# A change to a kernel

A Trainium2 kernel in raw Bass. Each change is traced through the code before it is run; then its result is given, and at the end why.

## The inputs

From the reference program:

~~~python
kernel_name = 'mk_flamingo_gated_d1_seqx_r4_2bcc33'
~~~

The reference program's inputs, by name, type and shape:

~~~text
x: float32 [8, 256, 512]
ctx_2048: float32 [8, 256, 512]
mask_Bx1x2048_fk1: float32 [8, 1, 512]
g_xattn: float32 [1]
g_ffn: float32 [1]
L0_xattn_Wq: float32 [256, 256]
L0_xattn_bq: float32 [256]
L0_xattn_Wk: float32 [256, 256]
L0_xattn_bk: float32 [256]
L0_xattn_Wv: float32 [256, 256]
L0_xattn_bv: float32 [256]
L0_ffn_Wr: float32 [32, 512]
L0_ffn_U: float32 [32, 512, 16]
L0_ffn_V: float32 [32, 16, 512]
L0_ffn_attr: float32 [32, 32]
L0_ffn_Wa: float32 [1, 32]
~~~

## The kernel

This version passes the check below. Parts that the changes do not touch are left out, as marked.

~~~python
import concourse.bass as bass
from concourse import mybir
from contextlib import ExitStack
F32 = mybir.dt.float32
F32R = mybir.dt.float32r
ALU = mybir.AluOpType
ACT = mybir.ActivationFunctionType
AX_X = mybir.AxisListType.X
B, C, T = 8, 256, 512
D = 16
HG = 4
NG = 4
NT = T // 128
NC = C // 128
UNITS = HG * NT
E_, R = 32, 16
WU_COLS = E_ + E_ * R
FHALF = WU_COLS // 2
S0 = (FHALF - E_) // R
NEG = -1000000.0
EPS = 1e-5
LOAD_DMAS = 6
SENT = -3.0e38
PICK = 3.0e38
def build(nc, x, ctx_, mask, mask_cols, g_x, g_f, wqT, wkT, wvT, bq, bk, bv, wu, v2, attr, wa, out):
    with ExitStack() as st_:
        def sb(name, shape, dt=F32):
            return st_.enter_context(nc.sbuf_tensor(name, shape, dt))
        def sem(name):
            return st_.enter_context(nc.semaphore(name))
        def scratch(name, shape):
            return nc.dram_tensor(name, shape, F32, kind="Internal").ap()
        q_parts = scratch("q_parts", (B * NC * 2 * 128, T))
        k_parts = scratch("k_parts", (B * NC * 3 * 128, T))
        q_mask_rows = scratch("q_mask_rows", (B * 4, T))
        k_mask_rows = scratch("k_mask_rows", (B * 4, T))
# ... lines 37 to 64 left out
        mask_bc = sb("mask_bc", [128, T])
        qf, kf = sb("qf", [128, T]), sb("kf", [128, T])
        q_hi, q_lo = sb("q_hi", [128, T], F32R), sb("q_lo", [128, T], F32R)
        k_hi, k_lo = sb("k_hi", [128, T], F32R), sb("k_lo", [128, T], F32R)
        qa = sb("qa", [128, NG, HG, T], F32R)
        ka = sb("ka", [128, NG, HG, T], F32R)
# ... lines 71 to 123 left out
        m8q_hi, m8q_lo, m8k_hi, m8k_lo = hT_hi[0:B], hT_lo[0:B], zT_hi[0:B], zT_lo[0:B]
        def bank(name):
            return st_.enter_context(nc.psum_tensor(name, [128, 512], F32))
# ... lines 127 to 133 left out
        zeroed_v, zeroed_p = sem("zeroed_v"), sem("zeroed_p")
# ... lines 135 to 142 left out
        wq_split, wk_split, wv_split, wu_split, v2_split = (
            sem(n) for n in ("wq_split", "wk_split", "wv_split", "wu_split", "v2_split"))
        mask_rows_stored = sem("mask_rows_stored")
        x_loaded = sem("x_loaded")
        ctx_loaded = sem("ctx_loaded")
        mask_loaded = sem("mask_loaded")
        parts_stored = sem("parts_stored")
        slot_loaded = [sem(f"slot_loaded{g}") for g in range(NG)]
        max_stored = sem("max_stored")
        max_loaded = [sem(f"max_loaded{g}") for g in range(NG)]
        xres_loaded = sem("xres_loaded")
        y_stored = sem("y_stored")
        q_proj, k_proj, v_proj = sem("q_proj"), sem("k_proj"), sem("v_proj")
# ... lines 156 to 164 left out
        q_biased, k_biased, q_hi_done, k_hi_done = (
            sem(n) for n in ("q_biased", "k_biased", "q_hi_done", "k_hi_done"))
# ... lines 167 to 178 left out
        q_masked, k_masked, q_split, k_split = (
            sem(n) for n in ("q_masked", "k_masked", "q_split", "k_split"))
        sm_ready, v_ready = sem("sm_ready"), sem("v_ready")
        def wait(eng, s, value):
            if isinstance(value, int) and value <= 0:
                return
            eng.wait_ge(s, value)
        idle = {}
        def wait_apart(eng, place, *waits):
            for s, value in waits:
                wait(eng, s, value)
            eng.memset(carrier[0:1, place:place + 1], 0.0)
        def low_part(eng, lo, full, hi, done):
            eng.tensor_tensor(lo, full, hi.bitcast(F32), ALU.subtract).then_inc(done, 1)
        def before(b, g):
            return (b, g - 1) if g else (b - 1, NG - 1)
        def ahead(b, g):
            return (b, g + 2) if g < 2 else (b + 1, g - 2)
        MAX_BANKS = [v % 3 for v in range(NG * UNITS - 1)] + [1]
        def max_bank_of(g, u):
            return max_bank[MAX_BANKS[g * UNITS + u]]
        def max_bank_age(g, u):
            v = g * UNITS + u
            return next(n for n in range(1, NG * UNITS) if MAX_BANKS[v - n] == MAX_BANKS[v])
        MAX_SHARE = ((1, 1, 1, 1, 2), (1, 1, 1, 1, 0), (1, 1, 1, 1, 1), (1, 1, 1, 1, 1),
                     (1, 1, 1, 1, 0), (1, 1, 1, 1, 1), (0, 1, 0, 0, 0), (1, 0, 0, 1, 0))
        assert sum(map(sum, MAX_SHARE)) == 2 * UNITS
        def max_share(b, g, s, i):
            places = [n for step in MAX_SHARE for n in step]
            place = (g % 2 * NT + s) * 5 + i
            first = sum(places[:place])
            for p in range(first, first + places[place]):
                yield *ahead(b, g // 2 * 2 + p // UNITS), p % UNITS
        def batches(eng, body, peeled=1):
            for b in range(peeled):
                body(b, b == 0, False, True)
            with eng.Fori(peeled, B - 2) as b:
                body(b, False, False, True)
            body(B - 2, False, False, False)
            body(B - 1, False, True, False)
        block = st_.enter_context(nc.Block())
        @block.sync
        def _(sp):
            def load_x(b):
                wait(sp, xn_split, b * 2)
                rows = x[bass.ds(b * C, C), :]
                sp.dma_start(x_sb[:], rows.rearrange("(c p) t -> p c t", p=128)).then_inc(x_loaded, 16)
            def load_ctx(b):
                wait(sp, ctx_split, b * 2)
                rows = ctx_[bass.ds(b * C, C), :]
                sp.dma_start(ctx_sb[:], rows.rearrange("(c p) t -> p c t", p=128))\
                  .then_inc(ctx_loaded, 16)
            def load_mask(b):
                wait(sp, q_masked, b * 2)
                wait(sp, k_masked, b * 2)
                row = mask[bass.ds(b, 1)].rearrange("b o t -> (b o t)").partition_broadcast(128)
                sp.dma_start(mask_bc[:], row).then_inc(mask_loaded, 16)
            def load_xres(h):
                wait(sp, xp_done, h)
                sp.dma_start(x_res[:], x[bass.ds(h * 128, 128), :]).then_inc(xres_loaded, 16)
            def store_k(b, ct):
                wait(sp, k_split, b * 2 + (ct + 1))
                rows = k_parts[bass.ds((b * NC + ct) * 384, 384), :].rearrange("(r p) t -> p r t", p=128)
                twice = k_hi[:].bitcast(F32).unsqueeze(1).to_broadcast([128, 2, T])
                sp.dma_start(rows[:, 0::2], twice).then_inc(parts_stored, 16)
                sp.dma_start(rows[:, 1], k_lo[:].bitcast(F32)).then_inc(parts_stored, 16)
            def store_q(b, ct):
                wait(sp, q_split, b * 2 + (ct + 1))
                rows = q_parts[bass.ds((b * NC + ct) * 256, 256), :].rearrange("(r p) t -> p r t", p=128)
                sp.dma_start(rows[:, 0], q_hi[:].bitcast(F32)).then_inc(parts_stored, 16)
                sp.dma_start(rows[:, 1], q_lo[:].bitcast(F32)).then_inc(parts_stored, 16)
            def load_slot(b, g):
                wait(sp, parts_stored, b * 128 + (g // 2 + 1) * 64)
                wait(sp, exp_logits, (b * NG + (g + 1 - NG)) * UNITS)
                if isinstance(b, int) and b == 0:
                    wait(sp, zeroed_v, g + 1)
                    wait(sp, zeroed_p, g + 1)
                for side, src, parts, starts in ((qa, q_parts, 2, (0, 0)), (ka, k_parts, 3, (0, 1))):
                    rows = src[bass.ds((b * NC + g // 2) * (parts * 128), parts * 128), :]\
                        .rearrange("(k h) t -> k h t", h=8)
                    heads = slice(g % 2 * HG, g % 2 * HG + HG)
                    for n, start in enumerate(starts):
                        sp.dma_start(side[n * 32:(n + 1) * 32, g].bitcast(F32),
                                     rows[start * D:start * D + 32, heads]).then_inc(slot_loaded[g], 16)
                for side, src in ((qa, q_mask_rows), (ka, k_mask_rows)):
                    rows = src[bass.ds(b * 4, 4), :].unsqueeze(1).to_broadcast([4, HG, T])
                    sp.dma_start(side[64:68, g].bitcast(F32), rows).then_inc(slot_loaded[g], 16)
            def max_to_rows(b, g):
                G = b * NG + g
                wait(sp, max_T_copied, G + 1)
                rows = max_rows[bass.ds(G * 32, 32), :]
                sp.dma_start(rows, neg_max_T[:].bitcast(F32)).then_inc(max_stored, 16)
                wait(sp, max_stored, (G + 1) * 16)
                sp.dma_start(qa[96:98, g].bitcast(F32),
                             rows.rearrange("(h j tt) t -> h j (tt t)", h=2, j=HG)).then_inc(max_loaded[g], 16)
            def store_y(h):
                wait(sp, y_done, h + 1)
                sp.dma_start(out[bass.ds(h * 128, 128), :], y[:]).then_inc(y_stored, 16)
            def load_weights(full, src, done):
                sp.dma_start(full, src.rearrange("(c p) o -> p c o", p=128)).then_inc(done, 16)
            load_x(0)
            load_ctx(0)
# ... lines 281 to 288 left out
            for dst, src in ((mcols[:], mask_cols), (gates[:, 0:1], g_x.partition_broadcast(128)),
                             (gates[:, 1:2], g_f.partition_broadcast(128)),
                             (attr_sb, attr.rearrange("s a -> (s a)").partition_broadcast(128)),
                             (wa_sb[:], wa.rearrange("o a -> (o a)").partition_broadcast(128))):
                sp.dma_start(dst, src).then_inc(small_consts, 16)
            load_weights(wu_sb, wu, wu_loaded)
            wait(sp, mask_step, 6)
            for r in range(4):
                sp.dma_start(q_mask_rows.rearrange("(b r) t -> b r t", r=4)[:, r, :],
                             (m8q_hi, m8q_lo)[r % 2].bitcast(F32)).then_inc(mask_rows_stored, 16)
                sp.dma_start(k_mask_rows.rearrange("(b r) t -> b r t", r=4)[:, r, :],
                             (m8k_hi, m8k_lo, m8k_lo, m8k_hi)[r].bitcast(F32)).then_inc(mask_rows_stored, 16)
            store_k(0, 0)
            store_q(0, 0)
            wait(sp, mask_rows_stored, 128)
            load_slot(0, 0)
            load_slot(0, 1)
            wait(sp, wq_split, 1)
            wait(sp, wk_split, 1)
            wait(sp, wv_split, 1)
            for k in range(NT):
                sp.dma_start(v2_sb[k], v2[k * 128:(k + 1) * 128, :]).then_inc(v2_loaded, 16)
# ... lines 311 to 318 left out
            max_to_rows(0, 0)
            def body(b, first, last, inputs_left):
                if not first:
                    load_slot(b, 3)
# ... lines 323 to 343 left out
                    store_q(b + 1, 1)
                    load_slot(b + 1, 2)
                    max_to_rows(b + 1, 0)
                if inputs_left:
                    load_mask(b + 2)
            batches(sp, body)
            store_y(B * 2 - 2)
            load_xres(B * 2 - 1)
            store_y(B * 2 - 1)
            sp.wait_ge(y_stored, B * NC * 16)
        @block.gpsimd
        def _(pool):
            idle[pool] = pool.alloc_register("pool_idle")
            pool.reg_mov(idle[pool], 0)
            for g in (0, 1):
                pool.memset(qa[64:96, g].bitcast(F32), 0.0).then_inc(zeroed_p, 1)
            pool.wait_ge(zeroed_p, 2)
            pool.memset(minus_half[:], -0.5).then_inc(ident_ready, 1)
# ... lines 362 to 368 left out
            def ln_x(b):
                wait(pool, mv_done, b * 2 + 2)
                wait(pool, xn_done, b * 2)
                pool.tensor_tensor(var_eps[:], mv[:, :, 1], eps_sb[:], ALU.add).then_inc(ln_step, 1)
                pool.tensor_tensor(neg_mean[:], mv[:, :, 0], minus_one[:], ALU.mult).then_inc(ln_step, 1)
                pool.wait_ge(ln_step, b * 4 + 2)
                pool.tensor_tensor(rstd[:], var_eps[:], minus_half[:], ALU.pow).then_inc(ln_step, 1)
                pool.wait_ge(ln_step, b * 4 + 3)
                pool.tensor_tensor(shift[:], neg_mean[:], rstd[:], ALU.mult).then_inc(ln_step, 1)
            def ln_xp(h):
                wait(pool, mv2_done, h + 1)
                wait(pool, h_done, h)
                pool.tensor_tensor(var_eps2[:], mv2[:, 1:2], eps_sb[:, 0:1], ALU.add).then_inc(ln2_step, 1)
                pool.tensor_tensor(neg_mean2[:], mv2[:, 0:1], minus_one[:, 0:1], ALU.mult).then_inc(ln2_step, 1)
                pool.wait_ge(ln2_step, h * 4 + 2)
                pool.tensor_tensor(rstd2[:], var_eps2[:], minus_half[:, 0:1], ALU.pow).then_inc(ln2_step, 1)
                pool.wait_ge(ln2_step, h * 4 + 3)
                pool.tensor_tensor(shift2[:], neg_mean2[:], rstd2[:], ALU.mult).then_inc(ln2_step, 1)
            def split_xn(b):
                wait(pool, q_proj, b * 2)
                for ct in range(NC):
                    pool.wait_ge(xn_hi_done, b * 2 + (ct + 1))
                    low_part(pool, xn_lo[:, ct], x_sb[:, ct], xn_hi[:, ct], xn_split)
            def split_ctx(b):
                for c in range(NC):
                    pool.wait_ge(ctx_hi_done, b * 2 + (c + 1))
                    low_part(pool, ctx_lo[:, c], ctx_sb[:, c], ctx_hi[:, c], ctx_split)
            def mask_q(b, ct):
                pool.wait_ge(q_biased, b * 2 + (ct + 1))
                pool.wait_ge(mask_loaded, b * 16 + 16)
                pool.tensor_tensor(qf[:], qf[:], mask_bc[:], ALU.mult).then_inc(q_masked, 1)
            def mask_k(b, ct):
                pool.wait_ge(k_biased, b * 2 + (ct + 1))
                pool.wait_ge(mask_loaded, b * 16 + 16)
                pool.tensor_tensor(kf[:], kf[:], mask_bc[:], ALU.mult).then_inc(k_masked, 1)
            def split_q(b, ct):
                pool.wait_ge(q_hi_done, b * 2 + (ct + 1))
                low_part(pool, q_lo[:], qf[:], q_hi[:], q_split)
            def split_k(b, ct):
                pool.wait_ge(k_hi_done, b * 2 + (ct + 1))
                low_part(pool, k_lo[:], kf[:], k_hi[:], k_split)
            def mask_columns(b):
                wait(pool, v_ready, b * NG)
                pool.tensor_tensor(carrier[0:1, 7:8], minus_half[0:1, 0:1], minus_half[0:1, 0:1], ALU.mult)
                pool.tensor_tensor(sm_cols[:], mcols[:, bass.ds(b * NT, NT)], ones[:], ALU.mult).then_inc(sm_ready, 1)
            def place_v(b, g):
                pool.wait_ge(v_biased_done, b * 2 + 2)
                if g == 0:
                    pool.wait_ge(sm_ready, b + 1)
                wait(pool, pv_step, (b * NG + (g + 1 - NG)) * NT)
                src = v_biased[:, :, g * HG * D:(g + 1) * HG * D].rearrange("p s (j d) -> p s j d", j=HG)
                sm = sm_cols[:].unsqueeze(2).unsqueeze(3).to_broadcast([128, NT, HG, D])
                pool.tensor_tensor(v_ext[:, g, :, :, 0:D], src, sm, ALU.mult).then_inc(v_ready, 1)
            ln_x(0)
            pool.wait_ge(wq_hi_done, 1)
            low_part(pool, wq_lo[:], wq_sb, wq_hi[:], wq_split)
            split_xn(0)
            pool.wait_ge(wv_hi_done, 1)
            low_part(pool, wv_lo[:], wv_sb, wv_hi[:], wv_split)
            mask_q(0, 0)
            split_q(0, 0)
            pool.wait_ge(q_split, 1)
            for g in (2, 3):
                pool.memset(qa[64:96, g].bitcast(F32), 0.0).then_inc(zeroed_p, 1)
            pool.wait_ge(zeroed_p, NG)
            mask_k(0, 1)
            split_k(0, 1)
            mask_q(0, 1)
# ... lines 437 to 447 left out
            ln_x(1)
            def body(b, first, last, inputs_left):
                place_v(b, NG - 1)
                if not last:
# ... lines 452 to 476 left out
        def _(act):
            def exp_unit(b, g, s, j):
                S = (b * NG + g) * NT + s
                if j == 0:
                    wait(act, pv_step, S - 1)
                act.wait_ge(exp_logits, S * HG + (j + 1))
                act.activation(probs[:, s % 2, j], exp_bank[j % 2][:], ACT.Exp).then_inc(exp_done, 1)
            def copy_max_T(b, g):
                G = b * NG + g
                act.wait_ge(max_T, G + 1)
                wait(act, max_stored, G * 16)
                act.activation(neg_max_T[:], bankB[0:2 * UNITS, 0:128], ACT.Copy).then_inc(max_T_copied, 1)
            def copy_pv(b, g):
                G = b * NG + g
                act.wait_ge(pv_step, G * NT + NT)
                wait(act, pv_T, G)
                act.activation(pv_sb[:], pv_bank[:], ACT.Copy).then_inc(pv_copied, 1)
            def normalise_x(b, ct):
                act.wait_ge(ln_step, b * 4 + 4)
                act.activation(x_sb[:, ct], x_sb[:, ct], ACT.Identity,
                               bias=shift[:, ct:ct + 1], scale=rstd[:, ct:ct + 1]).then_inc(xn_done, 1)
            def high_xn(b, ct):
                act.wait_ge(xn_done, b * 2 + (ct + 1))
                wait(act, q_proj, b * 2)
                act.activation(xn_hi[:, ct], x_sb[:, ct], ACT.Copy).then_inc(xn_hi_done, 1)
            def high_ctx(b, c):
                act.wait_ge(ctx_loaded, b * 16 + 16)
                wait(act, k_proj, b * 2)
                wait(act, v_proj, b * 2)
                act.activation(ctx_hi[:, c], ctx_sb[:, c], ACT.Copy).then_inc(ctx_hi_done, 1)
            def bias_q(b, ct):
                act.wait_ge(q_proj, b * 2 + (ct + 1))
                wait(act, parts_stored, (b * 2 + ct) * 64)
                act.activation(qf[:], bankB[:], ACT.Identity, bias=bq_sb[:, ct:ct + 1], scale=0.25)\
                   .then_inc(q_biased, 1)
            def bias_k(b, ct, bank=bankB):
                act.wait_ge(k_proj, b * 2 + (ct + 1))
                wait(act, parts_stored, (b * 2 + ct) * 64)
                act.activation(kf[:], bank[:], ACT.Identity, bias=bk_sb[:, ct:ct + 1])\
                   .then_inc(k_biased, 1)
            def high_q(b, ct):
                act.wait_ge(q_masked, b * 2 + (ct + 1))
                act.activation(q_hi[:], qf[:], ACT.Copy).then_inc(q_hi_done, 1)
            def high_k(b, ct):
                act.wait_ge(k_masked, b * 2 + (ct + 1))
                act.activation(k_hi[:], kf[:], ACT.Copy).then_inc(k_hi_done, 1)
            def normalise_xp(h):
                act.wait_ge(ln2_step, h * 4 + 4)
                wait(act, h_T, h)
                act.activation(h_sb[:], xp[:], ACT.Identity, bias=shift2[:], scale=rstd2[:]).then_inc(h_done, 1)
            def high_hT(h):
                act.wait_ge(h_T, h + 1)
                wait(act, ffn_in, h * 2)
                act.activation(hT_hi[:], bankA[:], ACT.Copy).then_inc(hT_hi_done, 1)
            def exp_scores(h):
                act.wait_ge(neg_top_done, h + 1)
                act.activation(escore[:], scores[:, 0:E_], ACT.Exp, bias=neg_top[:], accum_out=esum[:])\
                   .then_inc(escore_done, 1)
            def high_zT(h):
                act.wait_ge(z_T, h + 1)
                wait(act, ffn_out, h)
                act.activation(zT_hi[:], bankA[:], ACT.Copy).then_inc(zT_hi_done, 1)
            def high_weights(loaded, value, full, hi, done):
                act.wait_ge(loaded, value)
                act.activation(hi, full, ACT.Copy).then_inc(done, 1)
# ... lines 542 to 545 left out
            normalise_x(0, 0)
            normalise_x(0, 1)
            high_xn(0, 0)
            high_xn(0, 1)
            bias_k(0, 0, bankA)
            high_weights(v_consts, 32, wv_sb, wv_hi[:], wv_hi_done)
            high_k(0, 0)
            act.wait_ge(bq_scaled, 1)
            bias_q(0, 0)
            act.wait_ge(small_consts, 80)
            act.activation(tanh_g[:], gates[:], ACT.Tanh).then_inc(tanh_done, 1)
            high_q(0, 0)
            high_weights(wu_loaded, 16, wu_sb, wu_hi[:], wu_hi_done)
            act.wait_ge(aw_step, 2)
            act.activation(aw_th[:], aw_lin[:], ACT.Tanh, scale=0.5).then_inc(tanh_done, 1)
            bias_k(0, 1, bankA)
            bias_q(0, 1)
            high_k(0, 1)
# ... lines 564 to 568 left out
            copy_max_T(0, 0)
            def body(b, first, last, inputs_left):
                for g in range(NG):
                    late, half = b * 2 - 2 + g // 2, b * 2 - 1 + g // 2
# ... lines 573 to 602 left out
                                if s == 1 and j == 0 and ffn:
                                    high_hT(half)
                                if s == 1 and j == 1 and (g == 1 or not last):
                                    copy_max_T(*((b, 2) if g == 1 else (b + 1, 0)))
                                if s == 2 and j == 0 and ffn:
                                    exp_scores(half)
            batches(act, body, peeled=2)
            high_zT(B * 2 - 2)
            copy_pv(B - 1, NG - 1)
            normalise_xp(B * 2 - 1)
            high_hT(B * 2 - 1)
            exp_scores(B * 2 - 1)
            high_zT(B * 2 - 1)
        @block.vector
        def _(dve):
            idle[dve] = dve.alloc_register("dve_idle")
            dve.reg_mov(idle[dve], 0)
            def x_stats(b, ct):
                if ct == 0:
                    dve.wait_ge(x_loaded, b * 16 + 16)
                    wait(dve, xn_done, b * 2)
                dve.bn_stats(stats[:, ct], x_sb[:, ct]).then_inc(stats_done, 1)
            def x_mean_var(b):
                for ct in range(NC):
                    wait_apart(dve, ct, (stats_done, b * 2 + (ct + 1)))
                    dve.bn_aggr(mv[:, ct], stats[:, ct]).then_inc(mv_done, 1)
            def bias_v(b, i):
                dve.wait_ge(v_proj, b * 2 + (i + 1))
                wait(dve, v_ready, b * NG)
                dve.tensor_tensor(v_biased[:, 2 * i:2 * i + 2], (bankA, bankB)[i][:].rearrange("p (s c) -> p s c", s=2),
                                  bv_sb[:].unsqueeze(1).to_broadcast([128, 2, C]), ALU.add)\
                   .then_inc(v_biased_done, 1)
            def max_unit(b, g, u):
                U = (b * NG + g) * UNITS + u
                dve.wait_ge(max_logits, U + 1)
                if u == 0:
                    wait(dve, max_parts, b * NG + g - 1)
                dve.tensor_reduce(neg_max[:, g % 2, u:u + 1], max_bank_of(g, u)[:], AX_X, ALU.max, negate=True)\
                   .then_inc(max_done, 1)
            def split_max(b, g):
                G = b * NG + g
                dve.wait_ge(max_done, (G + 1) * UNITS)
                wait(dve, max_T, G)
                dve.tensor_copy(neg_max_parts[:, 0:UNITS], neg_max[:, g % 2]).then_inc(max_hi, 1)
                dve.wait_ge(max_hi, G + 1)
                dve.tensor_tensor(neg_max_parts[:, UNITS:], neg_max[:, g % 2],
                                  neg_max_parts[:, 0:UNITS].bitcast(F32), ALU.subtract).then_inc(max_parts, 1)
            def norm_attn(b, g):
                G = b * NG + g
                dve.wait_ge(pv_T, G + 1)
                src = (bankB, bankA)[g % 2][:].rearrange("p (s j e) -> p s j e", s=NT, j=HG)
                wait(dve, attn_normed, G)
                dve.reciprocal(rsum[:], src[:, :, :, D]).then_inc(norm_step, 1)
                dve.wait_ge(norm_step, G * 2 + 1)
                tm = tm_gate[:, bass.ds(b * NT, NT)].unsqueeze(2).to_broadcast([128, NT, HG])
                dve.tensor_tensor(rscale[:], rsum[:], tm, ALU.mult).then_inc(norm_step, 1)
                dve.wait_ge(norm_step, G * 2 + 2)
                if g % 2 == 0:
                    wait(dve, attn_back, b * 2 + g // 2)
                dst = attn_T[:, :, (g % 2) * 64:(g % 2) * 64 + 64].rearrange("p s (j d) -> p s j d", j=HG)
                dve.tensor_tensor(dst, src[:, :, :, 0:D],
                                  rscale[:].unsqueeze(3).to_broadcast([128, NT, HG, D]), ALU.mult)\
                   .then_inc(attn_normed, 1)
            def add_attn(h):
                dve.wait_ge(attn_back, h + 1)
                dve.wait_ge(xres_loaded, h * 16 + 16)
                wait(dve, h_done, h)
                wait(dve, y_done, h)
                dve.tensor_tensor(xp[:], bankA[:], x_res[:], ALU.add).then_inc(xp_done, 1)
            def xp_stats(h):
                dve.wait_ge(xp_done, h + 1)
                dve.bn_stats(stats2[:], xp[:]).then_inc(stats2_done, 1)
            def xp_mean_var(h):
                wait_apart(dve, 2, (stats2_done, h + 1))
                dve.bn_aggr(mv2[:], stats2[:]).then_inc(mv2_done, 1)
            def split_hT(h):
                dve.wait_ge(hT_hi_done, h + 1)
                dve.tensor_tensor(hT_lo[:], bankA[:], hT_hi[:].bitcast(F32), ALU.subtract).then_inc(hT_split, 1)
            def split_zT(h):
                dve.wait_ge(zT_hi_done, h + 1)
                dve.tensor_tensor(zT_lo[:], bankA[:], zT_hi[:].bitcast(F32), ALU.subtract).then_inc(zT_split, 1)
            ROUTER_STEPS = 10
            def router_wait(h, n):
                dve.wait_ge(router_step, h * ROUTER_STEPS + n)
            def pick(h, part):
# ... lines 688 to 696 left out
                if part == 2:
                    wait_apart(dve, 4, (router_step, h * ROUTER_STEPS + 3))
                    dve.match_replace(out=picked[:], in_to_replace=top2[:], in_values=scores[:],
                                      imm_value=PICK).then_inc(router_step, 1)
            def weigh(h, part):
                if part == 0:
                    router_wait(h, 4)
                    dve.wait_ge(escore_done, h + 1)
                    dve.scalar_tensor_tensor(epick[:], picked[:, 0:E_], PICK, escore[:], ALU.is_equal, ALU.mult,
                                             accum_out=epick_sum[:]).then_inc(router_step, 1)
                    router_wait(h, 5)
                    dve.scalar_tensor_tensor(eaw[:], epick[:], 1.0, aw[:], ALU.mult, ALU.mult,
                                             accum_out=eaw_sum[:])
                    dve.scalar_tensor_tensor(den[:], esum[:], 1e-8, epick_sum[:], ALU.mult, ALU.add)\
                       .then_inc(router_step, 1)
                if part == 1:
                    router_wait(h, 6)
                    dve.reciprocal(rden[:], den[:]).then_inc(router_step, 1)
                    router_wait(h, 7)
                    dve.tensor_scalar(gate_part[:], eaw_sum[:], rden[:], 0.2, ALU.mult, ALU.mult)\
                       .then_inc(router_step, 1)
                if part == 2:
                    router_wait(h, 8)
                    dve.tensor_scalar(wscale[:], gate_part[:], 0.9, rden[:], ALU.add, ALU.mult)\
                       .then_inc(router_step, 1)
                    router_wait(h, 9)
                    dve.tensor_scalar(gs[:], epick[:], wscale[:], tanh_g[:, 1:2], ALU.mult, ALU.mult)\
                       .then_inc(router_step, 1)
                if part == 3:
                    router_wait(h, 10)
                    wait(dve, z_T, h)
                    dve.wait_ge(ffn_in, h * 2 + 2)
                    dve.tensor_tensor(z[:, 0:S0 * R].rearrange("p (s r) -> p s r", r=R),
                                      bankA[:, E_:FHALF].rearrange("p (s r) -> p s r", r=R),
                                      gs[:, 0:S0].unsqueeze(2).to_broadcast([128, S0, R]), ALU.mult)\
                       .then_inc(z_done, 1)
                    dve.tensor_tensor(z[:, S0 * R:].rearrange("p (s r) -> p s r", r=R),
                                      bankB[:, 0:FHALF].rearrange("p (s r) -> p s r", r=R),
                                      gs[:, S0:].unsqueeze(2).to_broadcast([128, E_ - S0, R]), ALU.mult)\
                       .then_inc(z_done, 1)
            def add_ffn(h):
                dve.wait_ge(ffn_out, h + 1)
                wait(dve, y_stored, h * 16)
                dve.tensor_tensor(y[:], bankA[:], xp[:], ALU.add).then_inc(y_done, 1)
            dve.memset(ka[64:98, 0].bitcast(F32), 1.0).then_inc(zeroed_v, 1)
            for ct in range(NC):
                x_stats(0, ct)
# ... lines 744 to 749 left out
            dve.wait_ge(q_consts, 32)
            dve.tensor_scalar(bq_sb[:], bq_sb[:], 0.25, None, ALU.mult).then_inc(bq_scaled, 1)
            dve.wait_ge(mask_all_loaded, 16)
            dve.tensor_scalar(m8q, m8, NEG, None, ALU.mult).then_inc(mask_step, 1)
            dve.tensor_scalar(m8k, m8, -1.0, 1.0, ALU.mult, ALU.add).then_inc(mask_step, 1)
            dve.wait_ge(mask_step, 2)
            dve.tensor_copy(m8q_hi, m8q).then_inc(mask_step, 1)
            dve.tensor_copy(m8k_hi, m8k).then_inc(mask_step, 1)
            dve.wait_ge(mask_step, 4)
            dve.tensor_tensor(m8q_lo, m8q, m8q_hi.bitcast(F32), ALU.subtract).then_inc(mask_step, 1)
            dve.tensor_tensor(m8k_lo, m8k, m8k_hi.bitcast(F32), ALU.subtract).then_inc(mask_step, 1)
            dve.wait_ge(k_biased, 1)
            dve.wait_ge(mask_loaded, 16)
            dve.tensor_tensor(kf[:], kf[:], mask_bc[:], ALU.mult).then_inc(k_masked, 1)
            dve.memset(ka[64:98, 1].bitcast(F32), 1.0).then_inc(zeroed_v, 1)
            dve.wait_ge(k_hi_done, 1)
            low_part(dve, k_lo[:], kf[:], k_hi[:], k_split)
            dve.memset(scores[:], SENT)
            dve.memset(top2[:], SENT)
            dve.wait_ge(small_consts, 80)
            by_expert = "p (s a) -> p s a"
            dve.tensor_tensor(attr_wa.rearrange(by_expert, s=E_), attr_sb.rearrange(by_expert, s=E_),
                              wa_sb[:].unsqueeze(1).to_broadcast([128, E_, E_]), ALU.mult).then_inc(aw_step, 1)
            dve.wait_ge(aw_step, 1)
            dve.tensor_reduce(aw_lin[:], attr_wa.rearrange(by_expert, s=E_), AX_X, ALU.add).then_inc(aw_step, 1)
            dve.wait_ge(wu_hi_done, 1)
            low_part(dve, wu_lo[:], wu_sb, wu_hi[:], wu_split)
            for g in (2, 3):
                dve.memset(ka[64:98, g].bitcast(F32), 1.0).then_inc(zeroed_v, 1)
            dve.wait_ge(tanh_done, 2)
            dve.tensor_scalar(aw[:], aw_th[:], 0.5, 0.5, ALU.mult, ALU.add).then_inc(aw_step, 1)
            dve.tensor_scalar(tm_gate[:], mcols[:], tanh_g[:, 0:1], None, ALU.mult).then_inc(tm_gate_done, 1)
            for u in range(UNITS):
                max_unit(0, 0, u)
# ... lines 784 to 794 left out
            split_max(0, 1)
            def body(b, first, last, inputs_left):
                for g in range(NG):
                    late, half = b * 2 - 2 + g // 2, b * 2 - 1 + g // 2
# ... lines 799 to 839 left out
                                    weigh(half, 0)
                                if s == 2 and i == 3 and ffn:
                                    weigh(half, 1)
                                    weigh(half, 2)
                                if s == 3 and i == 0 and ffn:
                                    weigh(half, 3)
            batches(dve, body, peeled=2)
            norm_attn(B - 1, NG - 2)
            split_zT(B * 2 - 2)
            add_ffn(B * 2 - 2)
            norm_attn(B - 1, NG - 1)
            h = B * 2 - 1
            add_attn(h)
            xp_stats(h)
            xp_mean_var(h)
# ... lines 855 to 862 left out
        def _(pe):
            released = {"A": (z_done, 0), "B": (z_done, 0)}
            def take(name, s, value):
                wait(pe, *released[name])
                released[name] = (s, value)
            def product(dst, lhs, rhs, done):
                (lhs_hi, lhs_lo), (rhs_hi, rhs_lo) = lhs, rhs
                steps = [(a, r) for c in range(len(lhs_hi))
                         for a, r in ((lhs_hi[c], rhs_hi[c]), (lhs_hi[c], rhs_lo[c]), (lhs_lo[c], rhs_hi[c]))]
                for n, (a, r) in enumerate(steps):
                    mm = pe.matmul(dst, a, r, start=(n == 0), stop=(n == len(steps) - 1))
                if done is not None:
                    mm.then_inc(done, 1)
            def tiles(parts, count, cols=slice(None)):
                return [[t[:, c, cols] for c in range(count)] for t in parts]
            def column_tiles(parts):
                return [[t[:, k * 128:(k + 1) * 128] for k in range(NT)] for t in parts]
            def project_q(b, ct):
                pe.wait_ge(xn_split, b * 2 + 2)
                take("B", q_biased, b * 2 + (ct + 1))
                product(bankB[:], tiles((wq_hi, wq_lo), NC, slice(ct * 128, (ct + 1) * 128)),
                        tiles((xn_hi, xn_lo), NC), q_proj)
            def project_k(b, ct, name="B"):
                pe.wait_ge(ctx_split, b * 2 + 2)
                take(name, k_biased, b * 2 + (ct + 1))
                product((bankA if name == "A" else bankB)[:], tiles((wk_hi, wk_lo), NC, slice(ct * 128, (ct + 1) * 128)),
                        tiles((ctx_hi, ctx_lo), NC), k_proj)
            def project_v(b, i):
                take("AB"[i], v_biased_done, b * 2 + (i + 1))
                for s in range(2):
                    rows = slice((2 * i + s) * 128, (2 * i + s + 1) * 128)
                    product((bankA, bankB)[i][:, s * C:(s + 1) * C], tiles((ctx_hi, ctx_lo), NC, rows),
                            tiles((wv_hi, wv_lo), NC), v_proj if s else None)
            def max_unit(b, g, u):
                if u == 0:
                    pe.wait_ge(slot_loaded[g], b * (16 * LOAD_DMAS) + 16 * LOAD_DMAS)
                wait(pe, max_done, (b * NG + g) * UNITS + (u + 1 - max_bank_age(g, u)))
                j, tt = divmod(u, NT)
                pe.matmul(max_bank_of(g, u)[:], qa[0:96, g, j, tt * 128:(tt + 1) * 128], ka[0:96, g, j],
                          start=True, stop=True).then_inc(max_logits, 1)
            def exp_unit(b, g, s, j):
                if s == 0 and j == 0:
                    pe.wait_ge(max_loaded[g], b * 16 + 16)
                U = (b * NG + g) * UNITS + (s * HG + j)
                wait(pe, exp_done, U - 1)
                pe.matmul(exp_bank[j % 2][:], ka[0:98, g, j, s * 128:(s + 1) * 128], qa[0:98, g, j],
                          start=True, stop=True).then_inc(exp_logits, 1)
            def pv_half(b, g, s, half):
                G = b * NG + g
                if half == 0:
                    pe.wait_ge(exp_done, (G * NT + s + 1) * HG)
                    if s == 0:
                        pe.wait_ge(v_ready, G + 1)
                        wait(pe, pv_copied, G)
                cols = slice(half * (T // 2), (half + 1) * (T // 2))
                for j in range(HG):
                    mm = pe.matmul(pv_bank[32 * j:32 * j + 32, cols], v_ext[:, g, s, j], probs[:, s % 2, j, cols],
                                   start=(s == 0 and half == 0), stop=(s == NT - 1), skip_group_check=True)
                if half == 1:
                    mm.then_inc(pv_step, 1)
            def transpose_max(b, g):
                G = b * NG + g
                pe.wait_ge(max_parts, G + 1)
                take("B", max_T_copied, G + 1)
                pe.transpose(bankB[0:2 * UNITS, 0:128], neg_max_parts[:].bitcast(F32), ident[:]).then_inc(max_T, 1)
            def transpose4(dst, tiles, done):
                for k in range(NT):
                    mm = pe.transpose(dst[:, k * 128:(k + 1) * 128], tiles(k), ident[:])
                mm.then_inc(done, 1)
            def transpose_pv(b, g):
                G = b * NG + g
                pe.wait_ge(pv_copied, G + 1)
                take("BA"[g % 2], attn_normed, G + 1)
                transpose4((bankB, bankA)[g % 2], lambda k: pv_sb[:, k * 128:(k + 1) * 128], pv_T)
            def transpose_attn(h):
                pe.wait_ge(attn_normed, h * 2 + 2)
                take("A", xp_done, h + 1)
                transpose4(bankA, lambda k: attn_T[:, k], attn_back)
            def transpose_h(h):
                pe.wait_ge(h_done, h + 1)
                take("A", hT_split, h + 1)
                transpose4(bankA, lambda k: h_sb[:, k * 128:(k + 1) * 128], h_T)
            def ffn_first(h, n):
                if n == 0:
                    pe.wait_ge(hT_split, h + 1)
                take("AB"[n], z_done, h * 2 + n + 1)
                product((bankA, bankB)[n][:, 0:FHALF], column_tiles((hT_hi, hT_lo)),
                        tiles((wu_hi, wu_lo), NT, slice(n * FHALF, (n + 1) * FHALF)), ffn_in)
            def transpose_z(h):
                pe.wait_ge(z_done, h * 2 + 2)
                take("A", zT_split, h + 1)
                transpose4(bankA, lambda k: z[:, k * 128:(k + 1) * 128], z_T)
            def ffn_second(h):
                pe.wait_ge(zT_split, h + 1)
                take("A", y_done, h + 1)
                product(bankA[:], column_tiles((zT_hi, zT_lo)), tiles((v2_hi, v2_lo), NT), ffn_out)
# ... lines 959 to 964 left out
            for u in range(UNITS):
                max_unit(0, 0, u)
                if u == 6:
                    pe.wait_ge(wv_split, 1)
                    project_v(0, 0)
                if u == 9:
# ... lines 971 to 979 left out
            def body(b, first, last, inputs_left):
# ... lines 981 to 983 left out
                for g in range(NG):
                    late, half = b * 2 - 2 + g // 2, b * 2 - 1 + g // 2
                    even, ffn = g % 2 == 0, g >= 2 or not first
                    for s in range(NT):
                        def max_units(i):
                            if not (last and g >= 2):
                                for unit in max_share(b, g, s, i):
                                    max_unit(*unit)
# ... lines 992 to 997 left out
                            if even and s == 0 and i == 1 and not first:
                                transpose_z(late)
                            if even and s == 0 and i == 2:
                                transpose_max(b, g + 1)
                            if not even and s == 1 and i == 2 and ffn:
                                ffn_first(half, 0)
                        if even:
                            if s == 0 and not last:
                                project_k(b + 1, g // 2)
                            if s == 1 and ffn:
                                transpose_pv(*before(b, g))
                            if s == 2 and ffn:
                                transpose_attn(half)
# ... lines 1011 to 1023 left out
                            if s == 0 and (g == 1 or not last):
                                transpose_max(*((b, 2) if g == 1 else (b + 1, 0)))
                            if s == 1 and ffn:
                                ffn_first(half, 1)
                            if s == 3:
                                transpose_pv(*before(b, g))
            batches(pe, body)
            for half in range(2):
                pv_half(B - 1, NG - 1, NT - 1, half)
            transpose_z(B * 2 - 2)
            ffn_second(B * 2 - 2)
            transpose_pv(B - 1, NG - 1)
            h = B * 2 - 1
            transpose_attn(h)
            transpose_h(h)
            ffn_first(h, 0)
            ffn_first(h, 1)
            transpose_z(h)
            ffn_second(h)
def kernel(**inputs):
# ... lines 1044 to 1047 left out
    def column_tiles(v):
        return v.reshape(-1, 128).T
    def by_channel(v):
        return v.reshape(v.shape[:-1] + (NC, 128 // D, D)).swapaxes(-1, -2).reshape(v.shape)
# ... lines 1052 to 1071 left out
    for name, v in named.items():
        v = np.ascontiguousarray(v)
        arrays["in_" + name] = v
        aps.append(nc.dram_tensor("in_" + name, v.shape, mybir.dt.from_np(v.dtype), kind="ExternalInput").ap())
    out = nc.dram_tensor("out_0", (B * C, T), F32, kind="ExternalOutput").ap()
# ... lines 1077 to 1080 left out
~~~

## The check

Each version is built for the chip and then run in the instruction-level simulator with its race detector on. The run must end, and the outputs must be finite and agree with the reference within bounds. A version can fail by a data race, a semaphore race, a deadlock, NaN or inf, wrong values, a read of memory that it has not written, or a refusal by the build. The simulator fills memory that was never written with NaN and refuses most reads of bytes that still belong to an earlier tile.

## Change 1, to the kernel above

~~~diff
--- before.py
+++ after.py
@@ -146,7 +146,7 @@
         x_loaded = sem("x_loaded")
         ctx_loaded = sem("ctx_loaded")
         mask_loaded = sem("mask_loaded")
-        parts_stored = sem("parts_stored")
+        q_stored, k_stored = sem("q_stored"), sem("k_stored")
         slot_loaded = [sem(f"slot_loaded{g}") for g in range(NG)]
         max_stored = sem("max_stored")
         max_loaded = [sem(f"max_loaded{g}") for g in range(NG)]
@@ -240,29 +240,34 @@
                 wait(sp, k_split, b * 2 + (ct + 1))
                 rows = k_parts[bass.ds((b * NC + ct) * 384, 384), :].rearrange("(r p) t -> p r t", p=128)
                 twice = k_hi[:].bitcast(F32).unsqueeze(1).to_broadcast([128, 2, T])
-                sp.dma_start(rows[:, 0::2], twice).then_inc(parts_stored, 16)
-                sp.dma_start(rows[:, 1], k_lo[:].bitcast(F32)).then_inc(parts_stored, 16)
+                sp.dma_start(rows[:, 0::2], twice).then_inc(k_stored, 16)
+                sp.dma_start(rows[:, 1], k_lo[:].bitcast(F32)).then_inc(k_stored, 16)
             def store_q(b, ct):
                 wait(sp, q_split, b * 2 + (ct + 1))
                 rows = q_parts[bass.ds((b * NC + ct) * 256, 256), :].rearrange("(r p) t -> p r t", p=128)
-                sp.dma_start(rows[:, 0], q_hi[:].bitcast(F32)).then_inc(parts_stored, 16)
-                sp.dma_start(rows[:, 1], q_lo[:].bitcast(F32)).then_inc(parts_stored, 16)
-            def load_slot(b, g):
-                wait(sp, parts_stored, b * 128 + (g // 2 + 1) * 64)
+                sp.dma_start(rows[:, 0], q_hi[:].bitcast(F32)).then_inc(q_stored, 16)
+                sp.dma_start(rows[:, 1], q_lo[:].bitcast(F32)).then_inc(q_stored, 16)
+            def load_slot_side(b, g, side, src, parts, starts, mask_rows, stored):
                 wait(sp, exp_logits, (b * NG + (g + 1 - NG)) * UNITS)
                 if isinstance(b, int) and b == 0:
                     wait(sp, zeroed_v, g + 1)
                     wait(sp, zeroed_p, g + 1)
-                for side, src, parts, starts in ((qa, q_parts, 2, (0, 0)), (ka, k_parts, 3, (0, 1))):
-                    rows = src[bass.ds((b * NC + g // 2) * (parts * 128), parts * 128), :]\
-                        .rearrange("(k h) t -> k h t", h=8)
-                    heads = slice(g % 2 * HG, g % 2 * HG + HG)
-                    for n, start in enumerate(starts):
-                        sp.dma_start(side[n * 32:(n + 1) * 32, g].bitcast(F32),
-                                     rows[start * D:start * D + 32, heads]).then_inc(slot_loaded[g], 16)
-                for side, src in ((qa, q_mask_rows), (ka, k_mask_rows)):
-                    rows = src[bass.ds(b * 4, 4), :].unsqueeze(1).to_broadcast([4, HG, T])
-                    sp.dma_start(side[64:68, g].bitcast(F32), rows).then_inc(slot_loaded[g], 16)
+                rows = mask_rows[bass.ds(b * 4, 4), :].unsqueeze(1).to_broadcast([4, HG, T])
+                sp.dma_start(side[64:68, g].bitcast(F32), rows).then_inc(slot_loaded[g], 16)
+                wait(sp, stored, b * 64 + (g // 2 + 1) * 32)
+                rows = src[bass.ds((b * NC + g // 2) * (parts * 128), parts * 128), :]\
+                    .rearrange("(k h) t -> k h t", h=8)
+                heads = slice(g % 2 * HG, g % 2 * HG + HG)
+                for n, start in enumerate(starts):
+                    sp.dma_start(side[n * 32:(n + 1) * 32, g].bitcast(F32),
+                                 rows[start * D:start * D + 32, heads]).then_inc(slot_loaded[g], 16)
+            def load_slot_k(b, g):
+                load_slot_side(b, g, ka, k_parts, 3, (0, 1), k_mask_rows, k_stored)
+            def load_slot_q(b, g):
+                load_slot_side(b, g, qa, q_parts, 2, (0, 0), q_mask_rows, q_stored)
+            def load_slot(b, g):
+                load_slot_k(b, g)
+                load_slot_q(b, g)
             def max_to_rows(b, g):
                 G = b * NG + g
                 wait(sp, max_T_copied, G + 1)
@@ -293,15 +298,19 @@
                 sp.dma_start(dst, src).then_inc(small_consts, 16)
             load_weights(wu_sb, wu, wu_loaded)
             wait(sp, mask_step, 6)
-            for r in range(4):
-                sp.dma_start(q_mask_rows.rearrange("(b r) t -> b r t", r=4)[:, r, :],
-                             (m8q_hi, m8q_lo)[r % 2].bitcast(F32)).then_inc(mask_rows_stored, 16)
-                sp.dma_start(k_mask_rows.rearrange("(b r) t -> b r t", r=4)[:, r, :],
-                             (m8k_hi, m8k_lo, m8k_lo, m8k_hi)[r].bitcast(F32)).then_inc(mask_rows_stored, 16)
+            rows = q_mask_rows.rearrange("(b r) t -> b r t", r=4)
+            for r, part in enumerate((m8q_hi, m8q_lo)):
+                sp.dma_start(rows[:, r::2], part.bitcast(F32).unsqueeze(1).to_broadcast([B, 2, T]))\
+                  .then_inc(mask_rows_stored, 16)
+            rows = k_mask_rows.rearrange("(b r) t -> b r t", r=4)
+            for dst, part in ((rows[:, 0::3], m8k_hi), (rows[:, 1:3], m8k_lo)):
+                sp.dma_start(dst, part.bitcast(F32).unsqueeze(1).to_broadcast([B, 2, T]))\
+                  .then_inc(mask_rows_stored, 16)
             store_k(0, 0)
+            wait(sp, mask_rows_stored, 64)
+            load_slot_k(0, 0)
             store_q(0, 0)
-            wait(sp, mask_rows_stored, 128)
-            load_slot(0, 0)
+            load_slot_q(0, 0)
             load_slot(0, 1)
             wait(sp, wq_split, 1)
             wait(sp, wk_split, 1)
@@ -347,8 +356,8 @@
                 if inputs_left:
                     load_mask(b + 2)
             batches(sp, body)
+            load_xres(B * 2 - 1)
             store_y(B * 2 - 2)
-            load_xres(B * 2 - 1)
             store_y(B * 2 - 1)
             sp.wait_ge(y_stored, B * NC * 16)
         @block.gpsimd
@@ -423,11 +432,11 @@
             pool.wait_ge(wq_hi_done, 1)
             low_part(pool, wq_lo[:], wq_sb, wq_hi[:], wq_split)
             split_xn(0)
+            mask_k(0, 0)
+            split_k(0, 0)
             pool.wait_ge(wv_hi_done, 1)
             low_part(pool, wv_lo[:], wv_sb, wv_hi[:], wv_split)
-            mask_q(0, 0)
-            split_q(0, 0)
-            pool.wait_ge(q_split, 1)
+            pool.wait_ge(wv_split, 1)
             for g in (2, 3):
                 pool.memset(qa[64:96, g].bitcast(F32), 0.0).then_inc(zeroed_p, 1)
             pool.wait_ge(zeroed_p, NG)
@@ -506,12 +515,12 @@
                 act.activation(ctx_hi[:, c], ctx_sb[:, c], ACT.Copy).then_inc(ctx_hi_done, 1)
             def bias_q(b, ct):
                 act.wait_ge(q_proj, b * 2 + (ct + 1))
-                wait(act, parts_stored, (b * 2 + ct) * 64)
+                wait(act, q_stored, (b * 2 + ct) * 32)
                 act.activation(qf[:], bankB[:], ACT.Identity, bias=bq_sb[:, ct:ct + 1], scale=0.25)\
                    .then_inc(q_biased, 1)
             def bias_k(b, ct, bank=bankB):
                 act.wait_ge(k_proj, b * 2 + (ct + 1))
-                wait(act, parts_stored, (b * 2 + ct) * 64)
+                wait(act, k_stored, (b * 2 + ct) * 32)
                 act.activation(kf[:], bank[:], ACT.Identity, bias=bk_sb[:, ct:ct + 1])\
                    .then_inc(k_biased, 1)
             def high_q(b, ct):
@@ -549,12 +558,12 @@
             high_xn(0, 1)
             bias_k(0, 0, bankA)
             high_weights(v_consts, 32, wv_sb, wv_hi[:], wv_hi_done)
-            high_k(0, 0)
             act.wait_ge(bq_scaled, 1)
             bias_q(0, 0)
+            high_k(0, 0)
+            high_q(0, 0)
             act.wait_ge(small_consts, 80)
             act.activation(tanh_g[:], gates[:], ACT.Tanh).then_inc(tanh_done, 1)
-            high_q(0, 0)
             high_weights(wu_loaded, 16, wu_sb, wu_hi[:], wu_hi_done)
             act.wait_ge(aw_step, 2)
             act.activation(aw_th[:], aw_lin[:], ACT.Tanh, scale=0.5).then_inc(tanh_done, 1)
@@ -606,8 +615,9 @@
                                     copy_max_T(*((b, 2) if g == 1 else (b + 1, 0)))
                                 if s == 2 and j == 0 and ffn:
                                     exp_scores(half)
+                                if s == 3 and j == 2 and g == 3 and last:
+                                    high_zT(half)
             batches(act, body, peeled=2)
-            high_zT(B * 2 - 2)
             copy_pv(B - 1, NG - 1)
             normalise_xp(B * 2 - 1)
             high_hT(B * 2 - 1)
@@ -758,12 +768,12 @@
             dve.wait_ge(mask_step, 4)
             dve.tensor_tensor(m8q_lo, m8q, m8q_hi.bitcast(F32), ALU.subtract).then_inc(mask_step, 1)
             dve.tensor_tensor(m8k_lo, m8k, m8k_hi.bitcast(F32), ALU.subtract).then_inc(mask_step, 1)
-            dve.wait_ge(k_biased, 1)
+            dve.memset(ka[64:98, 1].bitcast(F32), 1.0).then_inc(zeroed_v, 1)
+            dve.wait_ge(q_biased, 1)
             dve.wait_ge(mask_loaded, 16)
-            dve.tensor_tensor(kf[:], kf[:], mask_bc[:], ALU.mult).then_inc(k_masked, 1)
-            dve.memset(ka[64:98, 1].bitcast(F32), 1.0).then_inc(zeroed_v, 1)
-            dve.wait_ge(k_hi_done, 1)
-            low_part(dve, k_lo[:], kf[:], k_hi[:], k_split)
+            dve.tensor_tensor(qf[:], qf[:], mask_bc[:], ALU.mult).then_inc(q_masked, 1)
+            dve.wait_ge(q_hi_done, 1)
+            low_part(dve, q_lo[:], qf[:], q_hi[:], q_split)
             dve.memset(scores[:], SENT)
             dve.memset(top2[:], SENT)
             dve.wait_ge(small_consts, 80)
@@ -843,9 +853,10 @@
                                     weigh(half, 2)
                                 if s == 3 and i == 0 and ffn:
                                     weigh(half, 3)
+                                if s == 3 and i == 3 and g == 3 and last:
+                                    split_zT(half)
             batches(dve, body, peeled=2)
             norm_attn(B - 1, NG - 2)
-            split_zT(B * 2 - 2)
             add_ffn(B * 2 - 2)
             norm_attn(B - 1, NG - 1)
             h = B * 2 - 1
@@ -1001,6 +1012,8 @@
                                 transpose_max(b, g + 1)
                             if not even and s == 1 and i == 2 and ffn:
                                 ffn_first(half, 0)
+                            if s == 3 and i == 1 and g == 3 and last:
+                                transpose_z(half)
                         if even:
                             if s == 0 and not last:
                                 project_k(b + 1, g // 2)
@@ -1027,11 +1040,11 @@
                                 ffn_first(half, 1)
                             if s == 3:
                                 transpose_pv(*before(b, g))
+                            if s == 3 and g == 3 and last:
+                                ffn_second(half)
             batches(pe, body)
             for half in range(2):
                 pv_half(B - 1, NG - 1, NT - 1, half)
-            transpose_z(B * 2 - 2)
-            ffn_second(B * 2 - 2)
             transpose_pv(B - 1, NG - 1)
             h = B * 2 - 1
             transpose_attn(h)
~~~

### Trace

1. Hunks, in order.
- `parts_stored` becomes `q_stored` and `k_stored`.
- `store_k` and `store_q` increment their own semaphore. `load_slot` becomes `load_slot_k` plus `load_slot_q`, each loading its mask rows first and then its parts into `ka` or `qa`.
- The mask-row stores go from eight DMAs to four, and the wait from 128 to 64. `load_slot_k(0, 0)` moves before `store_q(0, 0)`.
- Tail: `load_xres(B * 2 - 1)` moves before `store_y(B * 2 - 2)`.
- Pool prologue: it takes `mask_k(0, 0)` and `split_k(0, 0)`, and waits on `wv_split` instead of `q_split`.
- `bias_q` and `bias_k` wait on the split semaphores at 32 per half.
- ACT prologue: `high_k(0, 0)` follows `bias_q(0, 0)`, and `high_q` precedes the Tanh.
- DVE prologue: it masks and splits q, and the `ka[64:98, 1]` memset comes earlier.
- `transpose_z`, `high_zT`, `split_zT` and `ffn_second` for half 14 move into the last body (bankA, `z_T`, `zT_hi_done`, `zT_split`, `ffn_out`).

2. Do the store counts agree? Each store issues two DMAs, 32 in all. After `store_k(b, ct)`, `k_stored` reaches `b * 64 + (ct + 1) * 32`. The load waits `b * 64 + (g // 2 + 1) * 32`: 32 for (0,0), 64 for (0,2), 480 for (7,0), 512 for (7,3). These match. `bias_k(b, ct)` waits `(b * 2 + ct) * 32`: 0, 32, up to 480.

3. Can a later store's increments fill an earlier wait? The Trainium skill's DMA page warns that two DMAs in flight on one semaphore can satisfy an intermediate value. `store_k(0, 1)` needs `k_split` 2, which follows `k_biased` 2, and `bias_k(0, 1)` waited for `k_stored` 32. The first pair has fully landed before the second is issued. The same chain holds for q through `q_split`, `q_biased` and `q_stored`. Each wait is for a full pair, so the shared count is sound.

4. Did `bias_q` need the k half of the old wait? It writes `qf`; later `q_hi` and `q_lo` are rewritten. Their readers, the q stores and the q split among them, are covered by `q_stored`. `kf`, `k_hi` and `k_lo` are covered by `k_stored`. `mask_bc` is guarded by both `q_masked` and `k_masked` at `b * 2`. Nothing crosses over.

5. Slot loads. `slot_loaded[g]` gets one mask DMA and two part DMAs per side, six in all, 96, equal to `16 * LOAD_DMAS`. Mask rows go to partitions 64 to 67 after `zeroed_v` and `zeroed_p` for b = 0, and after `exp_logits` for later batches, since those waits still head `load_slot_side`. For (1,0) that is `(4 + 1 - 4) * 16` = 16 exp logits, the whole previous use of slot 0. The mask DMA now precedes the `stored` wait, but it reads only the mask DRAM rows, written once in the prologue.

6. Mask rows. q: `rows[:, 0::2]` takes hi at 0 and 2, `rows[:, 1::2]` takes lo at 1 and 3, as the old `r % 2` gave. k: `rows[:, 0::3]` takes hi at 0 and 3, `rows[:, 1:3]` takes lo, equal to the tuple (hi, lo, lo, hi). Source `[B, 2, T]` is a middle-dimension repeat with partitions in dim 0; the destination names each element once. Four DMAs give 64, and the wait precedes the first slot load of either side. All count increments are needed, so it covers the k and the q rows.

7. Prologue ordering: is there a cycle? Pool runs `ln_x(0)`, the wq low part, `split_xn(0)`, `mask_k(0, 0)` (needs `k_biased` 1, which ACT gives before any of its moved lines), then `split_k` (needs `k_hi_done` 1). ACT reaches `high_k` after `bias_q(0, 0)`, which needs `q_proj` 1; that rests on `xn_split` 2 and the wq split, both earlier on Pool, and `bq_scaled`, earlier on DVE. `high_q` needs `q_masked` 1 from DVE, which waits only `q_biased` 1 and `mask_loaded`. DVE then waits `q_hi_done` 1, which ACT issues next. The SP waits `k_split` 1, loads, then waits `q_split` 1. No arrow returns. PE's first issue lines are left out; the chain needs only its two first projections.

8. Mixed incrementers. `q_masked` and `q_split` get their first count from DVE and the second from Pool. Pool's `mask_q(0, 1)` waits `q_biased` 2, and `bias_q(0, 1)` waits `q_stored` 32, which follows the DVE `q_split`. The two increments are ordered, so `high_q(0, 0)` cannot be met by the Pool one. The k counts now all come from Pool.

9. Moved memsets. The `zeroed_v` sequence stays g 0, 1, 2, 3 on DVE. `qa[64:96, 2..3]` is cleared after `wv_split` 1 rather than `q_split` 1. Could staged weights lie there? The alias lines are left out. Pool's wq and wv low parts precede it, and `mask_k` has waited `k_biased` 1, so k's first projection, and with it the wk split, is past. The `ka` slot 1 memset loses the `k_biased` wait; its bytes' aliases, if any, cannot be seen. Its printed writers, the slot 1 loads, wait `zeroed_v` 2.

10. Tail on SP. `load_xres(15)` waits `xp_done` 15, given by `add_attn(14)`, fed by `transpose_attn(14)` in the last body at g = 2, s = 2. It needs no `y_done` or `y_stored`, so preceding `store_y(14)` stalls nothing. `x_res` has been read by then.

11. Moved half 14. In body 7 with g = 3, `half` = 14 - 1 + 1 = 14, equal to `B * 2 - 2`. DVE: `weigh(14, 3)` at s = 3, i = 0 gives `z_done` 30, needing `ffn_in` 30 from PE at s = 1 and `escore_done` 15 from ACT at s = 2. PE: `transpose_z(14)` at i = 1 waits `z_done` 30, and bankA's release is `z_done` 29. ACT: `high_zT(14)` at j = 2 waits `z_T` 15 and `ffn_out` 14. DVE: `split_zT` at i = 3 waits `zT_hi_done` 15. PE: after `transpose_pv(7, 2)` into bankB, `ffn_second(14)` waits `zT_split` 15.

12. Could this hang? ACT's exp units before j = 2 need exp matmuls; PE stops at i = 1 only for DVE, whose weighing does not wait for those exp units. PE stops at `ffn_second` only for DVE's split, whose chain is `high_zT` behind exp units PE issues within the step. `norm_attn(7, 2)` follows the split on DVE, but its `pv_T` comes from the transpose ahead of `ffn_second`. No cycle.

13. Banks afterwards: bankA is released by `y_done` 15 before `transpose_pv(7, 3)` takes it. `add_ffn(14)` follows `norm_attn(7, 2)` on DVE and waits `ffn_out` 15. ACT and DVE reads of bankA are separated by `zT_hi_done`, and PE writes by `take`. `zT_hi` is rewritten only after `ffn_out` 14. No collision remains.

14. Weighing: no fault follows from the printed lines. The riskiest new access is `ffn_second(14)` writing bankA inside the last body, closed by its `zT_split` wait. The residue is the left-out aliases and any other user of the old names or counts. The forecast is that the check passes.

Verdict before the run: it passes the check (chance of passing: 85 in 100).

### Result

The version passed the check.

## Why change 1 passed

A near version failed with a semaphore race:

~~~text
SemaphoreRace: SP (I-125) waits for semaphore $130 parts_stored >= 96, which can be met by SP (I-116) (incremented it to 80), SP (I-117) (incremented it to 96) and also by SP (I-119) (incremented it to 112), SP (I-120) (incremented it to 128): on hardware the wait may pass after either.
~~~

From that version to this one:

~~~diff
--- before.py
+++ after.py
@@ -147,5 +147,5 @@
         ctx_loaded = sem("ctx_loaded")
         mask_loaded = sem("mask_loaded")
-        parts_stored = sem("parts_stored")
+        q_stored, k_stored = sem("q_stored"), sem("k_stored")
         slot_loaded = [sem(f"slot_loaded{g}") for g in range(NG)]
         max_stored = sem("max_stored")
@@ -241,11 +241,11 @@
                 rows = k_parts[bass.ds((b * NC + ct) * 384, 384), :].rearrange("(r p) t -> p r t", p=128)
                 twice = k_hi[:].bitcast(F32).unsqueeze(1).to_broadcast([128, 2, T])
-                sp.dma_start(rows[:, 0::2], twice).then_inc(parts_stored, 16)
-                sp.dma_start(rows[:, 1], k_lo[:].bitcast(F32)).then_inc(parts_stored, 16)
+                sp.dma_start(rows[:, 0::2], twice).then_inc(k_stored, 16)
+                sp.dma_start(rows[:, 1], k_lo[:].bitcast(F32)).then_inc(k_stored, 16)
             def store_q(b, ct):
                 wait(sp, q_split, b * 2 + (ct + 1))
                 rows = q_parts[bass.ds((b * NC + ct) * 256, 256), :].rearrange("(r p) t -> p r t", p=128)
-                sp.dma_start(rows[:, 0], q_hi[:].bitcast(F32)).then_inc(parts_stored, 16)
-                sp.dma_start(rows[:, 1], q_lo[:].bitcast(F32)).then_inc(parts_stored, 16)
+                sp.dma_start(rows[:, 0], q_hi[:].bitcast(F32)).then_inc(q_stored, 16)
+                sp.dma_start(rows[:, 1], q_lo[:].bitcast(F32)).then_inc(q_stored, 16)
             def load_slot_side(b, g, side, src, parts, starts, mask_rows, stored):
                 wait(sp, exp_logits, (b * NG + (g + 1 - NG)) * UNITS)
@@ -255,5 +255,5 @@
                 rows = mask_rows[bass.ds(b * 4, 4), :].unsqueeze(1).to_broadcast([4, HG, T])
                 sp.dma_start(side[64:68, g].bitcast(F32), rows).then_inc(slot_loaded[g], 16)
-                wait(sp, parts_stored, b * 128 + (g // 2 * 64 + stored))
+                wait(sp, stored, b * 64 + (g // 2 + 1) * 32)
                 rows = src[bass.ds((b * NC + g // 2) * (parts * 128), parts * 128), :]\
                     .rearrange("(k h) t -> k h t", h=8)
@@ -263,7 +263,7 @@
                                  rows[start * D:start * D + 32, heads]).then_inc(slot_loaded[g], 16)
             def load_slot_k(b, g):
-                load_slot_side(b, g, ka, k_parts, 3, (0, 1), k_mask_rows, 32)
+                load_slot_side(b, g, ka, k_parts, 3, (0, 1), k_mask_rows, k_stored)
             def load_slot_q(b, g):
-                load_slot_side(b, g, qa, q_parts, 2, (0, 0), q_mask_rows, 64)
+                load_slot_side(b, g, qa, q_parts, 2, (0, 0), q_mask_rows, q_stored)
             def load_slot(b, g):
                 load_slot_k(b, g)
@@ -516,10 +516,10 @@
             def bias_q(b, ct):
                 act.wait_ge(q_proj, b * 2 + (ct + 1))
-                wait(act, parts_stored, (b * 2 + ct) * 64)
+                wait(act, q_stored, (b * 2 + ct) * 32)
                 act.activation(qf[:], bankB[:], ACT.Identity, bias=bq_sb[:, ct:ct + 1], scale=0.25)\
                    .then_inc(q_biased, 1)
             def bias_k(b, ct, bank=bankB):
                 act.wait_ge(k_proj, b * 2 + (ct + 1))
-                wait(act, parts_stored, (b * 2 + ct) * 64)
+                wait(act, k_stored, (b * 2 + ct) * 32)
                 act.activation(kf[:], bank[:], ACT.Identity, bias=bk_sb[:, ct:ct + 1])\
                    .then_inc(k_biased, 1)
~~~

The easiest place to break was the partial wait for one side's stores. `load_slot_k` now reads `k_parts` without waiting for the q stores, so its count must show that the k stores have landed. `store_k` increments only `k_stored`, and `wait(sp, stored, b * 64 + (g // 2 + 1) * 32)` asks for 32 at (0,0) and 64 at (0,2).

The next k pair cannot fill an earlier wait, because `bias_k` waits for `(b * 2 + ct) * 32` before the values of that pair exist. The q side has the same chain through `q_stored`.

The near version kept one `parts_stored`. Its k side waited for `b * 128 + (g // 2 * 64 + stored)`, which is 96 for b = 0, g = 2, stored = 32. The message shows SP I-116 and I-117 raising it to 80 and 96, and I-119 and I-120 to 112 and 128. Those are likely `store_k(0, 1)` and `store_q(0, 1)`, with I-125 the wait in `load_slot_k(0, 2)`. Both pairs can be in flight together, so q increments could meet 96 before k had landed.

The rule is on the skill's DMA page and in the message: DMAs in flight on one semaphore finish independently, so an intermediate count does not say which landed. The old kernel used one semaphore too, but waited for all 64 of each half.

The trace in hindsight. The forecast was right.

Steps 2 and 3 decided it: the counts 32, 64, 480 and 512 recount correctly, and step 3 closes the shared count within each side through the bias waits. The near run shows what the separate names prevent, which the trace treated only briefly.

The pass settles, for the simulator, the doubts over hidden aliases of `ka` and `qa` in step 9. It also settles step 12, whose interleaving of exp units with `transpose_z` and `ffn_second` rested on loop lines left out. Step 7 left out PE's first issue lines as well. The chip was not run.

To carry over. When a wait for all stores is relaxed to a wait for some of them, check which other DMAs on that semaphore can be in flight at the wait; a partial count is sound only if each increment that the wait does not count is ordered after the wait or after the increments that it counts.
